# A change to a kernel

A Trainium2 kernel in raw Bass. Each change is traced through the code before it is run; then its result is given, and at the end why.

## The inputs

From the reference program:

~~~python
kernel_name = 'mk_seq_postln_d2_jaxref_r8_f0d519'
~~~

The reference program's inputs, by name, type and shape:

~~~text
L0_attn_x: float32 [4, 1024, 128]
L0_attn_in_proj_w: float32 [772, 128]
L0_attn_conv_w: float32 [512, 4]
L0_attn_conv_b: float32 [512]
L0_attn_dt_bias: float32 [4]
L0_attn_A_log: float32 [4]
L0_attn_D: float32 [4]
L0_attn_norm_w: float32 [256]
L0_attn_out_proj_w: float32 [128, 256]
L0_attn_gate_w: float32 [512, 128]
L0_attn_up_w: float32 [512, 128]
L0_attn_down_w: float32 [128, 512]
L0_attn_mixer_scale: float32 [128]
L0_attn_mlp_scale: float32 [128]
L0_ffn_W: float32 [8, 128, 128]
L0_ffn_b: float32 [8, 128]
L0_ffn_Wg: float32 [8, 128]
L0_ffn_bg: float32 [8]
L1_attn_ln_g: float32 [128]
L1_attn_ln_b: float32 [128]
L1_attn_w_qkv: float32 [128, 384]
L1_attn_b_qkv: float32 [384]
L1_attn_w_rel: float32 [8, 16]
L1_attn_w_out: float32 [128, 128]
L1_attn_b_out: float32 [128]
L1_ffn_w_gate: float32 [128, 8]
L1_ffn_c_fc: float32 [8, 128, 384]
L1_ffn_c_proj: float32 [8, 192, 128]
~~~

## The kernel

This version passes the check below. Parts that the changes do not touch are left out, as marked.

~~~python
from contextlib import ExitStack
import numpy as np
import concourse.bass as bass
from concourse import mybir
F32 = mybir.dt.float32
BF16 = mybir.dt.bfloat16
I32 = mybir.dt.int32
U32 = mybir.dt.uint32
ALU = mybir.AluOpType
ACT = mybir.ActivationFunctionType
AX = mybir.AxisListType
P = 128
D = 128
B = 4
L = 1024
NT = L // P
HALF = L // 2
HT = NT // 2
# ... lines 19 to 27 left out
TOPK = 2
HEADS = 16
HD = D // HEADS
QUAD = 4
HALVES = 2 * HEADS // QUAD
# ... lines 33 to 37 left out
OWN_ROWS = len(PARTS) * HD
SCORE_ROWS = 2 * OWN_ROWS
QUADS = HEADS // 4
SHIFT_PARTS = 2
LEAD = 6
PAIRS_IN_SUMS = {1: 2, 2: 3, 3: 4, 4: 5, 5: 6, 6: 7}
MAXIMA_IN_SUMS = {0: (0, 1), 2: (2,), 3: (3,), 4: (4,), 5: (5,), 6: (6,), 7: (7,)}
# ... lines 45 to 57 stand in the diff
RMS_EPS = float(np.finfo(np.float32).eps)
LN_EPS = 1e-5
EX_SLOTS = 3
FAR = float(1 << 20)
ROW = D + 2
# ... lines 63 to 65 left out
CONVOLVED = [i for i, (H, n) in enumerate(PROJECTED) if n < CONV_TILES]
N_PROJ = len(PROJECTED)
N_CONV = len(CONVOLVED)
EXPERT_BANKS = (6, 7), (4, 5), (6, 7), (6, 7), (6, 7), (4, 5), (6, 7), (5, 6)
# ... lines 70 to 85 left out
def position_tables():
# ... lines 87 to 93 left out
    rows = np.repeat(np.stack([key_direct, key_swapped]), HEADS, axis=1).astype(np.float32)
    return query.astype(np.float32), rows
def build(nc, t):
    with ExitStack() as ctx:
        def sb(name, shape, dt=F32):
            return ctx.enter_context(nc.sbuf_tensor(name, shape, dt))
        def dram(name, shape, dt=F32):
            return nc.dram_tensor(name, shape, dt, kind="Internal").ap()
        pos_q_rows = dram("pos_q_rows", [OWN_ROWS, L], BF16)
        pos_k_rows = dram("pos_k_rows", [OWN_ROWS, HEADS, L], BF16)
# ... lines 104 to 109 stand in the diff
        ident = sb("ident", [P, P])
        ident16 = sb("ident16", [P, P], BF16)
# ... lines 112 to 114 left out
        after = sb("after", [P, P])
# ... lines 116 to 142 left out
        b_v = sb("b_v", [P, D])
        w_proj = sb("w_proj", [P, D])
# ... lines 145 to 151 stand in the diff
        y1 = raw[:, 0:2, TAPS - 1:TAPS - 1 + L]
        xbc = M[:, 4108:8204].rearrange("p (f n) -> p f n", f=CONV_TILES)
# ... lines 154 to 161 left out
        AQ = M[0:SCORE_ROWS + SHIFT_PARTS, 0:8192].bitcast(BF16).rearrange("p (h n) -> p h n", h=HEADS)
        BK = M[0:SCORE_ROWS + SHIFT_PARTS, 8192:16384].bitcast(BF16).rearrange("p (h n) -> p h n", h=HEADS)
# ... lines 164 to 168 left out
        qrest = T[:, 1024:2048]
        qf = T[:, 6656:7680]
        kf = T[:, 7680:8704]
        krest = T[:, 8704:9728]
        q3 = T[:, 9728:11264].bitcast(BF16).rearrange("p (s n) -> p s n", s=3)
        k3 = T[:, 11264:12800].bitcast(BF16).rearrange("p (s n) -> p s n", s=3)
        vall = T[:, 12800:12800 + NT * VROW].rearrange("p (t n) -> p t n", t=NT)
        pos_tab = T[:, 0:2 * L].rearrange("p (s n) -> p s n", s=2)
        pos_q = T[:, 2 * L:2 * L + HD * L // P]
        pos_k = T[:, 3 * L:4 * L]
        rest_q = T[:, 4 * L:4 * L + HD * L // P]
        q_parts = k3[:, :, 0:HD * L // P]
# ... lines 181 to 188 stand in the diff
        x1 = sb("x1", [P, NT, D])
        xa = sb("xa", [P, NT, D])
        x2 = sb("x2", [P, NT, D])
        xn = sb("xn", [P, NT, D])
        xnT = sb("xnT", [P, L])
        o_num, o_den = x1[:].rearrange("p t d -> p (t d)"), xa[:].rearrange("p t d -> p (t d)")
# ... lines 195 to 199 left out
        mix_sq = sb("mix_sq", [P, NT])
        rstd_mix = sb("rstd_mix", [P, NT])
# ... lines 202 to 207 stand in the diff
        dtz = sb("dtz", [P, NT, SSM_HEADS])
        dtu = sb("dtu", [P, NT, SSM_HEADS])
# ... lines 210 to 262 left out
        ps = ctx.enter_context(nc.psum_tensor("ps", [P, 8, HALF], F32))
        def sem(name):
            return ctx.enter_context(nc.semaphore(name))
        S = type("Stages", (), {n: sem(n) for n in """
# ... lines 267 to 272 left out
            ln_var ln_rstd eps_added normed route_psum route_shift route_exp
            gsel_ready gT_psum gT_sb bias_psum experts_psum experts_used moe_added
# ... lines 275 to 286 stand in the diff
            sem(n) for n in "ex_tr ex_xT_ready ex_up ex_silu_ready ex_hid_ready ex_down ex_out_ready ex_ids_ready "
                            "all_scattered".split())
        ex_scattered = sem("ex_scattered0"), sem("ex_scattered1")
        res_loaded = [sem(f"res_loaded{b}") for b in range(B)]
        stored = sem("stored")
        fin_step, fin_summed, fin_var_ready, fin_rstd_ready, fin_shift_ready, fin_out, fin_half = (
# ... lines 293 to 299 stand in the diff
                self.eng, self.sem, self.n = eng, semaphore, 0
            def mark(self, ins):
                self.n += 1
                ins.then_inc(self.sem, 1)
                return self.n
            def wait(self, n):
                self.eng.wait_ge(self.sem, n)
            def link(self, ins):
                self.wait(self.mark(ins))
        def bank(i):
            return ps[:, i, :]
        def tiles4(i):
            return ps[:, i, :].rearrange("p (t d) -> p t d", t=HT)
        def per_tile(ap):
            return ap.unsqueeze(2).to_broadcast([P, ap.shape[1], D])
        def own(H):
            return slice(H * HT, (H + 1) * HT)
        def half(H):
            return slice(H * HALF, (H + 1) * HALF)
# ... lines 319 to 322 left out
        SB, STB = 0, 4
        def run_bank(N):
# ... lines 325 to 330 stand in the diff
        def mlp_bank(i):
            return 5 + (i + 2) % 3
# ... lines 333 to 361 left out
        def _(sp):
# ... lines 363 to 377 left out
            for n, (qp, kp) in enumerate(PARTS):
                sp.dma_start(pos_k_rows[HD * n:HD * n + HD].rearrange("d h n -> (d h) n"), q3[:, kp, :]).then_inc(S.pos_stored, 16)
            sp.wait_ge(S.zero_rows, 2)
            sp.dma_start(expert_in.rearrange("(p c) d -> p c d", p=P),
                         blank[:].unsqueeze(1).to_broadcast([P, E * CAPACITY // P, ROW])).then_inc(S.zero_filled, 16)
# ... lines 383 to 385 left out
            def store_rows(b):
# ... lines 387 to 398 left out
                sp.wait_ge(S.v_ready, 2 * b + 2)
                sp.dma_start(v_rows[b], vall.rearrange("p t n -> p (t n)")).then_inc(S.v_stored, 16)
            def rows_of_quad(b, g):
                heads = slice(QUAD * g, QUAD * g + QUAD)
                sp.dma_start(BK[0:OWN_ROWS, heads, :], k_rows[b, :, heads, :]).then_inc(rows_back[g], 16)
                sp.dma_start(AQ[0:OWN_ROWS, heads, :], q_rows[b, :, heads, :]).then_inc(rows_back[g], 16)
            def position_rows():
# ... lines 406 to 409 left out
                sp.dma_start(BK[SCORE_ROWS:SCORE_ROWS + SHIFT_PARTS].rearrange("p h (r n) -> p (h r) n", n=P),
                             ones16[0:SHIFT_PARTS].unsqueeze(1).to_broadcast([SHIFT_PARTS, HEADS * NT, P])).then_inc(S.pos_back, 16)
            def values_of(b):
                sp.dma_start(v_now[:, b % 2].rearrange("p t n -> p (t n)"), v_rows[b]).then_inc(v_back[b % 2], 16)
# ... lines 414 to 425 left out
            def shift_rows_back(N):
# ... lines 427 to 429 left out
                q, qh = (N % HALVES) // 2, N % 2
                sp.dma_start(AQ[SCORE_ROWS:SCORE_ROWS + SHIFT_PARTS, QUAD * q:QUAD * q + QUAD, qh * HALF:(qh + 1) * HALF],
                             shift_rows.rearrange("(s h q) n -> s h (q n)", s=SHIFT_PARTS, h=QUAD))\
                    .then_inc(S.shift_back, 16)
            def heads_move(N):
                b, n = N // HALVES, N % HALVES
# ... lines 436 to 447 stand in the diff
                    sp.wait_ge(S.rows_stored, ROW_STORES * B)
                    sp.wait_ge(S.v_stored, 16 * B)
                    for b in range(2):
                        values_of(b)
                if N % 2 == 0 and N >= 2:
                    b, g = (N - 2) // HALVES, ((N - 2) % HALVES) // 2
                    if b + 1 < B:
                        sp.wait_ge(S.st_psum, 32 * N)
                        rows_of_quad(b + 1, g)
                    if g == 0 and 1 <= b < B - 1:
                        sp.wait_ge(S.pv_done, NT * HALVES * b)
# ... lines 459 to 465 stand in the diff
                sp.dma_start(cproj[:, s], t["c_proj"][e].rearrange("(j p) n -> p j n", p=FFH)).then_inc(ex_loaded[s], 16)
# ... lines 467 to 469 left out
            sp.wait_ge(S.st_psum, 32 * B * HALVES)
# ... lines 471 to 485 left out
            for b in range(B):
# ... lines 487 to 489 left out
                else:
                    for H, done in enumerate(((fin_half, HT), (fin_out, NT * b + HT))):
                        sp.wait_ge(*done)
                        sp.dma_start(out_v[b][:, own(1 - H)], fin[:, b, own(1 - H)]).then_inc(stored, 16)
            sp.wait_ge(stored, 16 * (B + 1))
        @block.tensor
        def _(pe):
            def transposes(src, dst, done, n=HT):
                for i in range(n):
                    last = nc.tensor.transpose(tile(dst, i), src(i), ident[:])
                last.then_inc(done, 1)
            def tile(a, n):
                return a[:, n * P:(n + 1) * P]
# ... lines 503 to 510 left out
            def keep_clock(at, n):
                for _ in range(n):
                    mm(bank(at), ident16[:], ones16[:].unsqueeze(1).to_broadcast([P, HT, P]))
# ... lines 514 to 534 left out
            def project(b, i):
# ... lines 536 to 541 left out
                mm(bank(proj_bank(i)), tile(w_in, (n + 2) % 6), xinT[:, half(H)]).then_inc(S.proj_psum, 1)
# ... lines 543 to 619 left out
            def qkv(b):
                for i in range(2):
                    for H in range(2):
# ... lines 623 to 628 left out
                        mm(bank(((5, 7), (6, 5))[i][H]), tile(w_qkv, i), xnT[:, half(H)]).then_inc(S.qk_psum, 1)
# ... lines 630 to 640 left out
            def hidden(b, n):
# ... lines 642 to 648 left out
                mm(bank(mlp_bank(2 * n)), tile(w_gate, f), xnT[:, half(H)]).then_inc(S.mlp_psum, 1)
                if n >= 1:
                    pe.wait_ge(S.gate_silu, 2 * HID_TILES * b + n)
                mm(bank(mlp_bank(2 * n + 1)), tile(w_up, f), xnT[:, half(H)]).then_inc(S.mlp_psum, 1)
# ... lines 653 to 659 left out
            def rows_turned_moe(b):
                pe.wait_ge(S.hid_ready, 2 * HID_TILES * (b + 1))
                for H, to in enumerate((7, 5)):
                    pe.wait_ge(S.normed, 6 * b + H + 1)
                    if b >= 1:
                        pe.wait_ge(*((S.v_ready, 2 * b - 1), (S.k_ready, 2 * b))[H])
                    transposes(lambda i: x2[:, H * HT + i, :], bank(to), S.xT_psum)
            def route(to, w):
                for i in range(NT):
                    last = mm(bank(to)[:, E * i:E * i + E], tile(xnT, i), w[:])
                last.then_inc(S.route_psum, 1)
            def route0(b):
                pe.wait_ge(S.xnT_ready, turned("moe", b) + 2)
                pe.wait_ge(S.skip_sum, 2 * b + 2)
                if b >= 1:
                    pe.wait_ge(S.v_ready, 2 * b)
# ... lines 676 to 680 left out
            def expert_biases(b):
                pe.wait_ge(S.gT_sb, b + 1)
                for H in range(2):
                    mm(bank(4 + H), gT, b_exp[:, half(H)]).then_inc(S.bias_psum, 1)
# ... lines 685 to 696 left out
            def score_matmul(pair, kh):
                N, i = pair // 16, pair % 16
                b, n = N // HALVES, N % HALVES
                head, b0 = QUAD * (n // 2) + i // HT, SB + 2 * (i % 2)
# ... lines 701 to 704 left out
                q0 = (n % 2) * HALF + (i % HT) * P
# ... lines 706 to 794 left out
            def tbank():
                if tbank_turns[0]:
                    pe.wait_ge(S.tbank_free, tbank_turns[0])
                tbank_turns[0] += 1
            def evacuated(runs):
                if runs > 0:
                    pe.wait_ge(S.pv_evac, runs)
# ... lines 802 to 808 left out
            def weight_matmul(unit):
                N, u = unit // 32, unit % 32
                kt, head = u // QUAD, QUAD * ((N % HALVES) // 2) + u % QUAD
                if u == 0:
                    pe.wait_ge(S.shift_back, 16 * N + 16)
                if unit >= 2:
                    pe.wait_ge(S.p_ready, unit - 1)
                for c in range(COL_GROUPS):
                    k0 = kt * P + COLS * c
                    last = mm(bank(STB + unit % 2)[COLS * c:COLS * c + COLS], BK[:, head, k0:k0 + COLS], AQ[:, head, half(N % 2)])
                last.then_inc(S.st_psum, 1)
            def pv_burst(step, part):
                N, kt = step // NT, step % NT
                b, n = N // HALVES, N % HALVES
                if part == 0:
                    if kt == 0 and n == 0:
                        pe.wait_ge(v_back[b % 2], 16 * (b // 2) + 16)
                    if kt == 0:
                        pe.wait_ge(S.tbank_free, tbank_turns[0])
                        evacuated(N - 1)
# ... lines 829 to 838 stand in the diff
                    last.then_inc(S.pv_done, 1)
            def heads_projected(b, H, to):
                pe.wait_ge(S.heads_ready, 2 * b + H + 1)
                for i in range(HT):
                    for c in range(COL_GROUPS):
                        last = mm(tile(bank(to), i)[quadrant(c)], columns(tile(xnT, H * HT + i), c), w_proj[:])
                last.then_inc(S.proj_out, 1)
            def kept_turned(b, H, to):
                pe.wait_ge(S.normed, 6 * B + 2 * b + H + 1)
                transposes(lambda i: kept(b)[:, H * HT + i, :], bank(to), S.xT_psum)
            def route1(b, to):
# ... lines 850 to 853 left out
                last.then_inc(S.route_psum, 1)
# ... lines 855 to 861 left out
            def after_attention(b, n, kt):
                to = spare_bank(n)
# ... lines 864 to 880 left out
            pe.wait_ge(S.v_ready, 2 * B)
# ... lines 882 to 886 left out
            for step in range(NT * HALVES * B):
                N, kt = step // NT, step % NT
                b, n = N // HALVES, N % HALVES
                unit, pair = QUAD * step, 16 + LEAD + 2 * step
                for part in range(PV_PARTS):
                    if step >= BURST_LAG:
                        pv_burst(step - BURST_LAG, part)
                    weight_matmul(unit + 2 * part)
                    if part == 0 and kt == SHIFT_AT and N < B * HALVES - 1:
                        shift_transpose(N + 1)
                    if part == 0 and b >= 1:
                        after_attention(b - 1, n, kt)
                    if pair < 16 * HALVES * B:
                        score_pair(pair + part)
                    weight_matmul(unit + 2 * part + 1)
            for step in range(NT * HALVES * B - BURST_LAG, NT * HALVES * B):
                for part in range(PV_PARTS):
# ... lines 904 to 912 stand in the diff
            route1(B - 1, 4)
            rank_sums(B - 1, 5)
# ... lines 915 to 966 left out
        def _(act):
            def tile(a, n):
                return a[:, n * P:(n + 1) * P]
# ... lines 970 to 974 left out
            def xnT_free(kind, b):
# ... lines 976 to 983 left out
                elif kind == "moe":
                    act.wait_ge(S.route_psum, b + 1)
                    act.wait_ge(S.experts_psum, 2 * E * (b + 1))
                else:
                    act.wait_ge(S.route_psum, B + b + 1)
            def evac_T(kind, b, banks, **affine):
                xnT_free(kind, b)
                for H in range(2):
                    act.wait_ge(S.xT_psum, turned(kind, b) + H + 1)
                    func = ACT.Identity if affine else ACT.Copy
                    nc.scalar.activation(xnT[:, half(H)], bank(banks[H]), func, **affine).then_inc(S.xnT_ready, 1)
# ... lines 995 to 1008 left out
            def evac_input(b):
                if b >= 1:
                    act.wait_ge(S.proj_psum, N_PROJ * b)
                for H, at in enumerate((TRB, SEGB)):
                    act.wait_ge(S.in_T_psum, 2 * b + H + 1)
                    nc.scalar.activation(xinT[:, half(H)], bank(at), ACT.Copy).then_inc(S.in_T, 1)
# ... lines 1015 to 1026 left out
            def evac_projection(b, i):
                H, n = PROJECTED[i]
                lo = H * HALF
# ... lines 1030 to 1036 left out
                else:
                    nc.scalar.activation(zg[:, n - CONV_TILES, half(H)], bank(proj_bank(i)), ACT.Silu).then_inc(S.proj_used, 1)
            def tap(b, j):
# ... lines 1040 to 1047 left out
                nc.scalar.activation(xbc[:, f, half(H)], raw[:, f, H * HALF:(H + 1) * HALF], ACT.Identity,
                                     scale=conv_w[:, f, 0:1], bias=conv_b[:, f:f + 1]).then_inc(S.tap0, 1)
            def silu_conv(b, j):
                H, f = PROJECTED[CONVOLVED[j]]
                act.wait_ge(S.conv_done, N_CONV * b + j + 1)
                nc.scalar.activation(xbc[:, f, half(H)], xbc[:, f, half(H)], ACT.Silu).then_inc(S.xbc_ready, 1)
            def evac_queries(b):
                for H in range(2):
                    act.wait_ge(S.qk_psum, 4 * b + H + 1)
                    nc.scalar.activation(qf[:, half(H)], bank((5, 7)[H]), ACT.Identity,
                                         scale=float(HD) ** -0.5, bias=b_q[:]).then_inc(S.q_ready, 1)
            def cut_part(b, s):
# ... lines 1060 to 1064 left out
                nc.scalar.activation(q3[:, s, :], qf if s == 0 else qrest, ACT.Copy).then_inc(S.q_part, 1)
                act.wait_ge(*((S.k_ready, 2 * b + 2) if s == 0 else (S.k_rest, 2 * b + s)))
                nc.scalar.activation(k3[:, s, :], kf if s == 0 else krest, ACT.Copy).then_inc(S.k_part, 1)
# ... lines 1068 to 1075 left out
            def evac_gates(b):
                act.wait_ge(S.gT_psum, b + 1)
                nc.scalar.activation(gT, bank(5)[0:NT * E, 0:P], ACT.Copy).then_inc(S.gT_sb, 1)
            def chunk_copy(b, c):
# ... lines 1080 to 1085 left out
                nc.scalar.activation(btok[:, c % 2], bank(TRB)[:, 2 * P:3 * P], ACT.Copy).then_inc(S.btok_ready, 1)
# ... lines 1087 to 1171 left out
                    gated_squares(m, HT - 1)
                    mixed_squares(m, 0)
# ... lines 1174 to 1180 stand in the diff
                act.wait_ge(S.proj_out, 2 * b + H + 1)
                nc.scalar.activation(xnT[:, half(H)], bank(at), ACT.Copy).then_inc(S.xnT_ready, 1)
            def row_copies(b, k):
# ... lines 1184 to 1186 left out
                nc.scalar.activation(xrow[:, :, k, 0:D], kept(b), ACT.Copy).then_inc(S.x3_kept, 1)
            def after_attention(b, n, u):
                if n == 3 and u in (19, 31):
# ... lines 1190 to 1192 left out
                    act.sem_inc(S.tbank_free, 1)
# ... lines 1194 to 1199 left out
            for unit in range(32 * HALVES * B):
                N, u = unit // 32, unit % 32
                b, n = N // HALVES, N % HALVES
                act.wait_ge(S.st_psum, unit + 1)
                step = unit // QUAD
                if unit % QUAD == 0 and step >= PROB_SETS:
                    act.wait_ge(S.pv_done, step + 1 - PROB_SETS)
                nc.scalar.activation(prob[:, QUAD * (step % PROB_SETS) + unit % QUAD, :], bank(STB + unit % 2), ACT.Exp)\
                    .then_inc(S.p_ready, 1)
                if u == EVAC_PV_AT and N > 0:
                    evac_pv(N - 1)
# ... lines 1211 to 1216 stand in the diff
                row_copies(B - 1, k)
            route_exp(2 * B - 1)
            table_of(ACT.Silu, 0)
            def evac_rows(e):
# ... lines 1221 to 1223 left out
                nc.scalar.activation(ex_xT[:, e % 2], bank(7 * (e % 2)), ACT.Copy).then_inc(ex_xT_ready, 1)
# ... lines 1225 to 1239 left out
            for b in range(B):
                act.wait_ge(fin_shift_ready, b + 1)
                for i in range(NT if b < B - 1 else HT):
                    nc.scalar.activation(fin[:, b, i, :], tile(bank(SUM_BANKS[2 * b + i // HT]), i % HT), ACT.Identity,
                                         scale=fin_rstd[:, b % 2, i:i + 1],
                                         bias=fin_shift[:, b % 2, i:i + 1]).then_inc(fin_out, 1)
        @block.gpsimd
        def _(pool):
            g = nc.gpsimd
            pool_c = [0]
            def const(ins):
                pool_c[0] += 1
                ins.then_inc(S.consts, 1)
# ... lines 1253 to 1314 left out
            for m, p, q in SLOTS:
# ... lines 1316 to 1321 left out
                if m == 0:
                    g.memset(vall, 1.0).then_inc(S.v_blank, 1)
# ... lines 1324 to 1354 left out
            def bias_rows(b):
                pool.wait_ge(S.normed, 6 * b + 6)
                g.tensor_tensor(kept(b), kept(b), b_proj[:].unsqueeze(1).to_broadcast([P, NT, D]), ALU.add).then_inc(S.res_bias, 1)
# ... lines 1358 to 1364 stand in the diff
                    pool.wait_ge(S.scattered, 16 * NT * TOPK * b)
                g.tensor_scalar(xrow[:, :, k, D:D + 1], idsf[:, :, k:k + 1], float(L * TOPK * b), None, ALU.add)\
# ... lines 1367 to 1380 left out
            def normalised(b, H):
                nth = 6 * B + 2 * b + H
                pool.wait_ge(S.ln_rstd, nth + 1)
                for i in range(H * HT, (H + 1) * HT):
                    row = kept(b)[:, i, :]
                    ins = g.tensor_scalar(row, row, mv[:, 0, i, 0:1], rstd[:, 0, i:i + 1], ALU.subtract, ALU.mult)
                    if i % HT == HT - 1:
                        ins.then_inc(S.normed, 1)
                    else:
                        mine.mark(ins)
            def row_copies(b, k):
                pool.wait_ge(S.normed, 6 * B + 2 * b + 2)
                mine.wait(mine.n)
                g.tensor_copy(xrow[:, :, k, 0:D], kept(b)).then_inc(S.x3_kept, 1)
# ... lines 1395 to 1397 left out
            def places(b):
# ... lines 1399 to 1412 left out
                for k in range(TOPK):
                    last = mine.mark(g.tensor_scalar(slotf[:, k], idxf[:, :, k], float(CAPACITY), None, ALU.mult))
# ... lines 1415 to 1418 left out
                mine.mark(g.tensor_copy(xrow[:, :, :, D + 1], top8[:, :, 0:TOPK]))
# ... lines 1420 to 1422 left out
                cut_rest(B - 1, s)
            pool.wait_ge(S.w_late, LATE_LOADED)
# ... lines 1425 to 1430 stand in the diff
                    for H in range(2):
                        heads_scaled(b, H)
# ... lines 1433 to 1460 left out
        def _(dve):
# ... lines 1462 to 1485 left out
            def late_preparations():
                dve.wait_ge(S.w_late, LATE_LOADED)
                v.tensor_scalar(b_q[:], b_q[:], float(HD) ** -0.5, None, ALU.mult).then_inc(S.late_ready, 1)
# ... lines 1489 to 1515 left out
            def normalise(src, dst, H, kind, nth):
                dve.wait_ge(S.ln_rstd, nth + 1)
                for i in range(H * HT, (H + 1) * HT):
                    ins = v.tensor_scalar(dst[:, i, :], src[:, i, :], mv[:, kind, i, 0:1], rstd[:, kind, i:i + 1],
                                          ALU.subtract, ALU.mult)
                    if i % HT == HT - 1:
                        ins.then_inc(S.normed, 1)
                    else:
                        mine.mark(ins)
            def route_logits(nth, at, bias):
                dve.wait_ge(S.route_psum, nth + 1)
                src = bank(at)[:, 0:NT * E].rearrange("p (t e) -> p t e", t=NT)
                if bias is not None:
                    v.tensor_tensor(lg[:], src, bias[:].unsqueeze(1).to_broadcast([P, NT, E]), ALU.add).then_inc(S.route_shift, 1)
# ... lines 1530 to 1532 left out
            def route_shift(nth):
                mine.link(v.tensor_reduce(red[:], lg[:], AX.X, ALU.max))
                v.tensor_tensor(lg[:], lg[:], red[:].unsqueeze(2).to_broadcast([P, NT, E]), ALU.subtract).then_inc(S.route_shift, 1)
# ... lines 1536 to 1582 left out
            def convolve(b, j):
                H, f = PROJECTED[CONVOLVED[j]]
                dve.wait_ge(S.tap0, N_CONV * b + j + 1)
                lo = H * HALF
                out = xbc[:, f, lo:lo + HALF]
                for k in range(1, TAPS):
                    ins = v.scalar_tensor_tensor(out, raw[:, f, lo + k:lo + k + HALF], conv_w[:, f, k:k + 1], out,
# ... lines 1590 to 1592 left out
                    else:
                        ins.then_inc(S.conv_done, 1)
# ... lines 1595 to 1615 left out
            def chunk_scaled(b, c):
# ... lines 1617 to 1623 left out
                v.tensor_tensor(ytok[:, c % 2], bank(STUB)[:, D_INNER:2 * D_INNER].rearrange("p (h d) -> p h d", h=SSM_HEADS),
                                decay[:, 2, c].unsqueeze(2).to_broadcast([P, SSM_HEADS, SSM_DIM]), ALU.mult).then_inc(S.yt_ready, 1)
            def gate(b, pair):
# ... lines 1627 to 1631 left out
                cols = slice(2 * P * pair, 2 * P * pair + 2 * P)
# ... lines 1633 to 1636 left out
                v.tensor_tensor(zg[:, :, cols], zg[:, :, cols], y1[:, :, cols], ALU.mult).then_inc(S.gated, 1)
            def mix_variance(b, H):
                dve.wait_ge(S.mix_psum, 2 * b + H + 1)
                v.tensor_copy(mix_sq[:, own(H)], bank(STUB)[:, H * HT:H * HT + HT]).then_inc(S.mix_var, 1)
            def mix_norm(b, H):
# ... lines 1642 to 1645 left out
                for i in range(HT):
                    n = H * HT + i
                    ins = v.scalar_tensor_tensor(x1[:, n, :], tiles4(MIX_BANK[H])[:, i, :], rstd_mix[:, n:n + 1],
# ... lines 1649 to 1651 left out
                    else:
                        ins.then_inc(S.x1_ready, 1)
            def rms_apply(b, H):
# ... lines 1655 to 1657 left out
                v.tensor_tensor(x1n[:, own(H), :], x1[:, own(H), :], per_tile(rstd3[:, own(H)]), ALU.mult).then_inc(S.xn3, 1)
            def hidden(b, n):
# ... lines 1660 to 1664 left out
                v.tensor_tensor(hidT[:, f, half(H)], silu_g[:, n % 2], bank(mlp_bank(2 * n + 1)), ALU.mult).then_inc(S.hid_ready, 1)
# ... lines 1666 to 1670 left out
            def skip_sum(b, H):
                dve.wait_ge(S.res_sum, b + 1)
                dve.wait_ge(S.down_psum, 2 * b + H + 1)
                v.tensor_tensor(xa[:, own(H), :], xa[:, own(H), :], tiles4(5 + H), ALU.add).then_inc(S.skip_sum, 1)
# ... lines 1675 to 1682 left out
            def bias_added(b):
                dve.wait_ge(S.experts_used, 2 * E * b + 8)
                for H in range(2):
                    dve.wait_ge(S.bias_psum, 2 * b + H + 1)
                    v.tensor_tensor(x2[:, own(H), :], x2[:, own(H), :], tiles4(4 + H), ALU.add).then_inc(S.moe_added, 1)
            def experts_scaled(b, k):
# ... lines 1689 to 1698 left out
                for e in range(HT):
                    for w in range(2):
# ... lines 1701 to 1703 left out
                        ins = v.scalar_tensor_tensor(x2[:, i, :], tiles4(EXPERT_BANKS[k][w])[:, e, :],
# ... lines 1705 to 1708 left out
                        else:
                            ins.then_inc(S.experts_used, 1)
# ... lines 1711 to 1724 left out
            def evac_keys(b, H):
                dve.wait_ge(S.qk_psum, 4 * b + 2 + H + 1)
                v.tensor_scalar(kf[:, half(H)], bank((6, 5)[H]), b_k[:], None, ALU.add).then_inc(S.k_ready, 1)
            def evac_values(b, H):
                dve.wait_ge(S.v_psum, 2 * b + H + 1)
# ... lines 1730 to 1744 stand in the diff
                    dve.wait_ge(S.down_psum, 2 * min(b + 2, B))
                if s == 1:
# ... lines 1747 to 1864 left out
            def evac_shift(N):
                dve.wait_ge(S.shiftT_psum, N + 1)
                if N > 0:
                    dve.wait_ge(S.shift_stored, 16 * N)
                v.tensor_copy(shiftT[:], bank(run_bank(N))[0:SHIFT_PARTS * 16, 0:P // 2].bitcast(BF16)).then_inc(S.shiftT_sb, 1)
# ... lines 1870 to 1883 stand in the diff
                mine.link(v.tensor_tensor(kept(b)[:, own(H), :], kept(b)[:, own(H), :], tiles4(at), ALU.add))
            def ranked(b, at):
                dve.wait_ge(S.rank_psum, b + 1)
                mine.mark(v.tensor_copy(ranks[:].rearrange("p t e -> p (t e)"), bank(at)[:, 0:NT * E]))
                mine.link(v.tensor_copy(counts[:].rearrange("p t e -> p (t e)"), bank(at)[:, NT * E:2 * NT * E]))
# ... lines 1889 to 1905 left out
            def places_end(b):
                for k in range(TOPK):
                    last = mine.mark(v.scalar_tensor_tensor(slotf[:, k], idxf[:, :, k], float(CAPACITY), posk[:, k],
                                                            ALU.mult, ALU.add))
                last = mine.mark(v.tensor_scalar(fark[:], okk[:], -FAR, FAR, ALU.mult, ALU.add))
                mine.wait(last)
                if b >= 1:
                    dve.wait_ge(S.scattered, 16 * NT * TOPK * b)
                mine.link(v.tensor_copy(xrow[:, :, :, D + 1], top8[:, :, 0:TOPK]))
                v.tensor_tensor(slot[:], slotf[:], fark[:], ALU.add).then_inc(S.slot_ready, 1)
            def after_attention(b, n, i):
                at = spare_bank(n)
                if n == 0 and i in INVERSE_AT:
                    inverse(b, 1, INVERSE_AT.index(i))
                if n in (1, 2) and i == 9:
                    heads_added(b, n - 1, at)
                    dve.sem_inc(S.tbank_free, 1)
                if n in (1, 2) and i == 13:
                    moments(kept(b), range(HT * (n - 1), HT * (n - 1) + 2))
# ... lines 1925 to 1928 left out
                if n == 4 and i == 9:
                    route_logits(B + b, at, None)
                    dve.sem_inc(S.tbank_free, 1)
# ... lines 1932 to 1945 left out
                if n == 6 and i == 9:
                    ranked(b, at)
                    dve.sem_inc(S.ranked, 1)
                    dve.sem_inc(S.tbank_free, 1)
            for pair in range(16 + LEAD + 16 * HALVES * B):
                if EARLY_PAIRS <= pair < 16 * HALVES * B:
# ... lines 1952 to 1955 left out
                    evac_shift(0)
                if pair >= 16 + LEAD:
                    N, i = (pair - 16 - LEAD) // 16, (pair - 16 - LEAD) % 16
                    if i == EVAC_SHIFT_AT and N < HALVES * B - 1:
                        evac_shift(N + 1)
                    if N % HALVES == HALVES - 1 and i in INVERSE_AT:
# ... lines 1962 to 1971 stand in the diff
                statistics(kept(B - 1), H, 0)
            for H in range(2):
# ... lines 1974 to 2026 left out
def kernel(**inputs):
# ... lines 2028 to 2030 left out
    query, key = position_tables()
# ... lines 2032 to 2063 left out
~~~

## The check

Each version is built for the chip and then run in the instruction-level simulator with its race detector on. The run must end, and the outputs must be finite and agree with the reference within bounds. A version can fail by a data race, a semaphore race, a deadlock, NaN or inf, wrong values, a read of memory that it has not written, or a refusal by the build. The simulator fills memory that was never written with NaN and refuses most reads of bytes that still belong to an earlier tile.

## Change 1, to the kernel above

~~~diff
--- before.py
+++ after.py
@@ -45,13 +45,15 @@
 EARLY_PAIRS = 11
 SHIFT_AT = 6
 EVAC_SHIFT_AT = 11
-INVERSE_AT = 10, 12
+INVERSE_AT = 5, 7
 COLS = 32
 COL_GROUPS = P // COLS
 PV_PARTS = 2
 PV_COLS = HALF // PV_PARTS
-VPAIR = 3 * HD
-VROW = VPAIR * HEADS // 2
+VSTEP = HD + 1
+VROW = VSTEP * HEADS
+DEN_COLS = 64
+LAST_ROWS = QUAD * HD
 PROB_SETS = 4
 BURST_LAG = 2
 EVAC_PV_AT = QUAD * BURST_LAG - 1
@@ -104,6 +106,8 @@
         q_rows = dram("q_rows", [B, OWN_ROWS, HEADS, L], BF16)
         k_rows = dram("k_rows", [B, OWN_ROWS, HEADS, L], BF16)
         v_rows = dram("v_rows", [B, P, NT * VROW])
+        head_sums = dram("head_sums", [2, QUADS, P, HALF])
+        den_rows = [dram(f"den_rows{H}", [P, DEN_COLS]) for H in range(2)]
         shift_rows = dram("shift_rows", [SHIFT_PARTS * 16, P], BF16)
         expert_in = dram("expert_in", [E * CAPACITY, ROW])
         expert_out = dram("expert_out", [TOPK * B * L, D])
@@ -145,7 +149,7 @@
         b_proj = sb("b_proj", [P, D])
         rel_own = sb("rel_own", [P, 1])
         rel_other = sb("rel_other", [P, 1])
-        M_COLS, T_COLS = 16396, 14336
+        M_COLS, T_COLS = 16396, 13952
         space = sb("space", [P, M_COLS + T_COLS])
         M, T = space[:, 0:M_COLS], space[:, M_COLS:M_COLS + T_COLS]
         raw = M[:, 0:4108].rearrange("p (f n) -> p f n", f=CONV_TILES)
@@ -181,8 +185,9 @@
         rest_k = T[:, 5 * L:6 * L]
         prob = T[:, 0:8192].rearrange("p (s n) -> p s n", s=PROB_SETS * QUAD)
         v_now = T[:, 8192:8192 + 2 * NT * VROW].rearrange("p (s t n) -> p s t n", s=2, t=NT)
-        pv_sb = T[:, 11264:11776]
-        xrow = T[:, 11776:11776 + NT * TOPK * ROW].rearrange("p (t k d) -> p t k d", t=NT, k=TOPK)
+        den_c = T[:, 10496:10496 + 2 * DEN_COLS]
+        pv_sb = T[:, 10864:11376]
+        xrow = T[:, 11376:11376 + NT * TOPK * ROW].rearrange("p (t k d) -> p t k d", t=NT, k=TOPK)
         x3_all = sb("x3_all", [P, B * NT, D])
         fill = sb("fill", [P, E])
         xin = sb("xin", [P, 2, NT, D])
@@ -202,6 +207,7 @@
         ss = sb("ss", [P, NT])
         rstd3 = sb("rstd3", [P, NT])
         warm = sb("warm", [P, 2])
+        o_rec = sb("o_rec", [P, HT, QUAD])
         smax = sb("smax", [P, 2, 16])
         shift16 = sb("shift16", [P, SHIFT_PARTS, 16], BF16)
         shiftT = sb("shiftT", [SHIFT_PARTS * 16, P], BF16)
@@ -275,12 +281,12 @@
             qk_psum v_psum q_ready k_ready q_part k_part q_rest k_rest v_ready rows_stored v_stored dve_step
             pos_back rows_back0 rows_back1 rows_back2 rows_back3 v_back0 v_back1
             s_psum s_max shift_hi shift_cut shiftT_psum shiftT_sb shift_stored shift_back
-            st_psum p_ready pv_done pv_evac heads_moved0 heads_moved1 den_inverse heads_ready tbank_free
+            st_psum p_ready pv_done pv_evac sums_stored heads_moved den_loaded den_inverse den_spread heads_ready last_heads_step tbank_free
             proj_out res_bias x3_kept pick16_ready rank_psum slot_ready row_ids rows_leaving scattered rows_out picked ranked pool_step
             """.split()})
         x_loaded = [sem(f"x_loaded{s}") for s in range(2)]
         v_back = S.v_back0, S.v_back1
-        heads_moved = S.heads_moved0, S.heads_moved1
+        LAST_TURNED, LAST_RECIP, LAST_READY, LAST_BACK, LAST_IN = range(1, 6)
         rows_back = S.rows_back0, S.rows_back1, S.rows_back2, S.rows_back3
         ex_loaded = [sem(f"ex_loaded{s}") for s in range(EX_SLOTS)]
         ex_tr, ex_xT_ready, ex_up, ex_silu_ready, ex_hid_ready, ex_down, ex_out_ready, ex_ids_ready, all_scattered = (
@@ -293,7 +299,6 @@
             sem(n) for n in "fin_step fin_summed fin_var_ready fin_rstd_ready fin_shift_ready fin_out fin_half".split())
         SUM_BANKS = 0, 7, 1, 2, 3, 4, 5, 6
         N_CONSTS = 18
-        MOVED = 2 * QUAD * 16
         N_LATE = 4
         class Steps:
             def __init__(self, eng, semaphore):
@@ -325,6 +330,12 @@
             return 6 + N % 2
         def spare_bank(n):
             return 6 + (n + 1) % 2
+        def sums_stored(N):
+            return 16 * (N + 1 + 2 * (N // HALVES) + (N % HALVES == HALVES - 1))
+        def half_moved(b, H):
+            return 16 * (HALVES * b + (HALVES - 1 + H if (b, H) != (B - 1, 1) else HALVES - 2))
+        def inverted(b, H):
+            return P if (b, H) != (B - 1, 1) else P - LAST_ROWS
         MIX_BANK = OUTB, YB
         def proj_bank(i):
             return OUTB if i % 2 == 0 else YB
@@ -436,12 +447,27 @@
                 q, qh = n // 2, n % 2
                 sp.wait_ge(S.pv_evac, N + 1)
                 if b >= 1:
-                    sp.wait_ge(S.heads_ready, 2 * b)
-                for g in range(QUAD):
-                    f = HD * (QUAD * q + g)
-                    for i, to in enumerate((o_num, o_den) if g % 2 == 0 else (o_den, o_num)):
-                        sp.dma_start(to[f:f + HD, half(qh)], pv_sb[COLS * g + HD * i:COLS * g + HD * i + HD, :])\
-                            .then_inc(heads_moved[qh], 16)
+                    sp.wait_ge(S.heads_ready, 2 * b - 1 + qh)
+                sp.dma_start(head_sums[qh, q], pv_sb[:]).then_inc(S.sums_stored, 16)
+                sp.wait_ge(S.sums_stored, sums_stored(N))
+                if N > 0:
+                    sp.wait_ge(S.heads_moved, 16 * N)
+                rows = head_sums[qh, q].rearrange("(g r) n -> g r n", r=COLS)
+                sp.dma_start(o_num[QUAD * HD * q:QUAD * HD * (q + 1), half(qh)], rows[:, 0:HD, :]).then_inc(S.heads_moved, 16)
+            def denominators_gathered(b, H):
+                rows = slice(0, inverted(b, H))
+                heads = head_sums[H].rearrange("q (g r) n -> (q g) r n", r=COLS)[0:inverted(b, H) // HD, HD, :]
+                sp.dma_start(den_c[rows, DEN_COLS * H:DEN_COLS * (H + 1)], heads.rearrange("h (r n) -> h r n", n=DEN_COLS))\
+                    .then_inc(S.den_loaded, 16)
+            def denominators_spread(b, H):
+                rows = slice(0, inverted(b, H))
+                sp.wait_ge(S.den_inverse, 4 * b + 2 * H + 2)
+                sp.dma_start(den_rows[H][rows], den_c[rows, DEN_COLS * H:DEN_COLS * (H + 1)]).then_inc(S.sums_stored, 16)
+                sp.wait_ge(S.sums_stored, sums_stored(min(HALVES * b + HALVES - 2 + H, HALVES * B - 2)) + (32 if (b, H) == (B - 1, 1) else 16))
+                if b + H > 0:
+                    sp.wait_ge(S.den_spread, 16 * (2 * b + H))
+                heads = den_rows[H][rows].rearrange("(h r) n -> h (r n)", r=HD).unsqueeze(1)
+                sp.dma_start(o_den[rows, half(H)], heads.to_broadcast([inverted(b, H) // HD, HD, HALF])).then_inc(S.den_spread, 16)
             for N in range(B * HALVES):
                 shift_rows_back(N)
                 if N == 0:
@@ -459,7 +485,13 @@
                         values_of(b + 1)
                 if N >= 1:
                     heads_move(N - 1)
-            heads_move(B * HALVES - 1)
+                if N >= HALVES - 1 and N % HALVES in (HALVES - 1, 0):
+                    b, H = (N - 1) // HALVES, (N - 1) % 2
+                    denominators_gathered(b, H)
+                    if N == HALVES * B - 1:
+                        denominators_gathered(b, 1)
+                    denominators_spread(b, H)
+            denominators_spread(B - 1, 1)
             def expert_weights(e):
                 s = e % EX_SLOTS
                 sp.dma_start(cfc[:, s], t["c_fc"][e]).then_inc(ex_loaded[s], 16)
@@ -829,10 +861,9 @@
                     pe.wait_ge(S.p_ready, QUAD * step + QUAD)
                 q0 = part * PV_COLS
                 for g in range(QUAD):
-                    head = QUAD * (n // 2) + g
-                    lo = VPAIR * (head // 2) + HD * (head % 2)
-                    last = nc.tensor.matmul(bank(run_bank(N))[COLS * g:COLS * g + 2 * HD, q0:q0 + PV_COLS],
-                                            v_now[:, b % 2, kt, lo:lo + 2 * HD],
+                    lo = VSTEP * (QUAD * (n // 2) + g)
+                    last = nc.tensor.matmul(bank(run_bank(N))[COLS * g:COLS * g + VSTEP, q0:q0 + PV_COLS],
+                                            v_now[:, b % 2, kt, lo:lo + VSTEP],
                                             prob[:, QUAD * (kt % PROB_SETS) + g, q0:q0 + PV_COLS],
                                             start=kt == 0 and part == 0, stop=kt == NT - 1, skip_group_check=True)
                 if part == PV_PARTS - 1:
@@ -904,9 +935,13 @@
                     pv_burst(step, part)
             pe.wait_ge(S.s_max, 16 * HALVES * B)
             pe.wait_ge(S.p_ready, 32 * HALVES * B)
-            keep_clock(5, 16)
-            for H in range(2):
-                heads_projected(B - 1, H, 2 + H)
+            heads_projected(B - 1, 0, 2)
+            evacuated(HALVES * B)
+            transposes(lambda i: tile(pv_sb, i), bank(run_bank(HALVES * B - 1)), S.last_heads_step)
+            pe.wait_ge(S.last_heads_step, LAST_READY)
+            transposes(lambda i: x2[:, i, :], bank(1), S.last_heads_step)
+            pe.wait_ge(S.last_heads_step, LAST_IN)
+            heads_projected(B - 1, 1, 3)
             keep_clock(5, 16)
             for H in range(2):
                 kept_turned(B - 1, H, H)
@@ -1174,7 +1209,7 @@
             def evac_pv(N):
                 act.wait_ge(S.pv_done, NT * (N + 1))
                 if N > 0:
-                    act.wait_ge(heads_moved[(N - 1) % 2], MOVED * ((N - 1) // 2 + 1))
+                    act.wait_ge(S.sums_stored, sums_stored(N - 1))
                 nc.scalar.activation(pv_sb[:], bank(run_bank(N)), ACT.Copy).then_inc(S.pv_evac, 1)
             def evac_kept(b, H, at):
                 act.wait_ge(S.xT_psum, turned("post", b) + H + 1)
@@ -1211,6 +1246,9 @@
                 if b >= 1:
                     after_attention(b - 1, n, u)
             evac_pv(HALVES * B - 1)
+            act.wait_ge(S.route_psum, 2 * B - 1)
+            act.wait_ge(S.last_heads_step, LAST_BACK)
+            nc.scalar.activation(xnT[P - LAST_ROWS:P, half(1)], bank(1)[P - LAST_ROWS:P], ACT.Copy).then_inc(S.last_heads_step, 1)
             for H in range(2):
                 evac_kept(B - 1, H, H)
             for k in range(TOPK):
@@ -1358,7 +1396,8 @@
             def heads_scaled(b, H):
                 if H == 0:
                     pool.wait_ge(*((S.route_psum, B + b) if b >= 1 else (S.v_psum, 2 * B)))
-                pool.wait_ge(S.den_inverse, 4 * b + 2 * H + 2)
+                pool.wait_ge(S.heads_moved, half_moved(b, H))
+                pool.wait_ge(S.den_spread, 16 * (2 * b + H + 1))
                 g.tensor_tensor(xnT[:, half(H)], o_num[:, half(H)], o_den[:, half(H)], ALU.mult).then_inc(S.heads_ready, 1)
             def row_numbers(b, k):
                 if b >= 1:
@@ -1425,6 +1464,7 @@
             pool.wait_ge(S.v_stored, 16 * B)
             for b in range(B):
                 bias_rows(b)
+            for b in range(B):
                 for k in range(TOPK):
                     row_numbers(b, k)
                 if b + 1 < B:
@@ -1730,15 +1770,10 @@
                 dve.wait_ge(S.v_blank, 1)
                 if b >= 1:
                     dve.wait_ge(S.v_stored, 16 * b)
-                for odd in range(2):
-                    out = vall[:, own(H)].rearrange("p t (h n) -> p t h n", n=VPAIR)[:, :, :, 2 * HD * odd:2 * HD * odd + HD]
-                    heads = tiles4((7, 6)[H]).rearrange("p t (h o d) -> p t h o d", o=2, d=HD)[:, :, :, odd, :]
-                    bias = b_v[:].rearrange("p (h o d) -> p h o d", o=2, d=HD)[:, :, odd, :]
-                    ins = v.tensor_tensor(out, heads, bias.unsqueeze(1).to_broadcast([P, HT, HEADS // 2, HD]), ALU.add)
-                    if odd:
-                        ins.then_inc(S.v_ready, 1)
-                    else:
-                        mine.mark(ins)
+                out = vall[:, own(H)].rearrange("p t (h d) -> p t h d", h=HEADS)[:, :, :, 0:HD]
+                v.tensor_tensor(out, tiles4((7, 6)[H]).rearrange("p t (h d) -> p t h d", h=HEADS),
+                                b_v[:].rearrange("p (h d) -> p h d", h=HEADS).unsqueeze(1)
+                                .to_broadcast([P, HT, HEADS, HD]), ALU.add).then_inc(S.v_ready, 1)
             def cut_rest(b, s):
                 dve.wait_ge(S.q_part, 3 * b + s + 1)
                 if s == 0:
@@ -1870,14 +1905,26 @@
                 dve.wait_ge(S.shiftT_sb, N + 1)
                 dve.sem_inc(S.tbank_free, 1)
             def inverse(b, H, part):
-                dve.wait_ge(heads_moved[H], QUADS * MOVED * (b + 1))
-                cols = slice(H * HALF + part * PV_COLS, H * HALF + (part + 1) * PV_COLS)
-                v.reciprocal(o_den[:, cols], o_den[:, cols]).then_inc(S.den_inverse, 1)
+                rows, n = slice(0, inverted(b, H)), DEN_COLS // PV_PARTS
+                dve.wait_ge(S.den_loaded, 16 * (2 * b + H + 1))
+                cols = slice(H * DEN_COLS + part * n, H * DEN_COLS + (part + 1) * n)
+                v.reciprocal(den_c[rows, cols], den_c[rows, cols]).then_inc(S.den_inverse, 1)
             def heads_scaled(b, H):
                 if H == 0:
                     dve.wait_ge(S.route_psum, B + b)
-                dve.wait_ge(S.den_inverse, 4 * b + 2 * H + 2)
-                v.tensor_tensor(xnT[:, half(H)], o_num[:, half(H)], o_den[:, half(H)], ALU.mult).then_inc(S.heads_ready, 1)
+                rows = slice(0, inverted(b, H))
+                dve.wait_ge(S.heads_moved, half_moved(b, H))
+                dve.wait_ge(S.den_spread, 16 * (2 * b + H + 1))
+                v.tensor_tensor(xnT[rows, half(H)], o_num[rows, half(H)], o_den[rows, half(H)], ALU.mult).then_inc(S.heads_ready, 1)
+            def last_heads():
+                N = HALVES * B - 1
+                dve.wait_ge(S.last_heads_step, LAST_TURNED)
+                o4 = bank(run_bank(N)).rearrange("p (t h d) -> p t h d", t=HT, h=QUAD)
+                v.reciprocal(o_rec[:], o4[:, :, :, HD]).then_inc(S.last_heads_step, 1)
+                dve.wait_ge(S.last_heads_step, LAST_RECIP)
+                out = x2[:, 0:HT, P - LAST_ROWS:P].rearrange("p t (h d) -> p t h d", h=QUAD)
+                v.tensor_tensor(out, o4[:, :, :, 0:HD], o_rec[:].unsqueeze(3).to_broadcast([P, HT, QUAD, HD]),
+                                ALU.mult).then_inc(S.last_heads_step, 1)
             def heads_added(b, H, at):
                 dve.wait_ge(S.proj_out, 2 * b + H + 1)
                 dve.wait_ge(S.res_bias, b + 1)
@@ -1962,10 +2009,11 @@
                         inverse(N // HALVES, 0, INVERSE_AT.index(i))
                     if N >= HALVES:
                         after_attention(N // HALVES - 1, N % HALVES, i)
-            heads_scaled(B - 1, 0)
             for part in range(PV_PARTS):
                 inverse(B - 1, 1, part)
-            heads_scaled(B - 1, 1)
+            for H in range(2):
+                heads_scaled(B - 1, H)
+            last_heads()
             dve.wait_ge(S.slot_ready, B - 1)
             for H in range(2):
                 heads_added(B - 1, H, 2 + H)
~~~

### Trace

1. The diff, hunk by hunk.
- Constants: `INVERSE_AT` 10,12 → 5,7. `VROW` 192 → 144. New `VSTEP`=9, `DEN_COLS`=64, `LAST_ROWS`=32.
- DRAM: `head_sums`, `den_rows`.
- T: `T_COLS` 13952, new `den_c`, moved `pv_sb` and `xrow`. New SBUF `o_rec`.
- Semaphores: `sums_stored`, single `heads_moved`, `den_loaded`, `den_spread`, `last_heads_step`. Three helper counts.
- SP: `heads_move` rewritten, gathers and spreads added, last `heads_move` dropped.
- PE: 9-column V matmul, and a tail through banks 7 and 1.
- ACT: `evac_pv` wait, plus a tail copy into `xnT[96:128]`.
- Pool: `heads_scaled` waits, `bias_rows` hoisted.
- DVE: V evacuation, `inverse`, `heads_scaled`, `last_heads`.

2. Space in T.
- `vall` is 12800+1152=13952, exactly `T_COLS`.
- `v_now` ends at 8192+2304=10496, and `den_c` spans 10496..10624.
- `pv_sb` spans 10864..11376, and `xrow` is 11376+2080=13456.
- These four attention-phase views do not overlap. The space shrinks by 384 columns and `o_rec` adds 16.

3. Do the moved views hit live older data? `pv_sb` now reaches into `q3`. SP waits `rows_stored` before `values_of`, and PV, `pv_done` and `evac_pv` follow from `v_back`, so ACT's write is ordered. `xrow` now also covers part of `k3` slice 0. Pool waits `v_stored, 16 * B`, while the row stores and their waits lie in omitted lines 387 to 398. That point stays open and carries no weight.

4. V layout. The memset writes 1.0 and DVE fills 0:8 of each 9, so column 8 stays one. Head h sits at 9h, and `lo = VSTEP * (QUAD * (n // 2) + g)` agrees. The output covers partitions 32g..32g+8. Each g has its own quadrant, so `start` on part 0 clears that quadrant's bits over the whole bank, and part 1 overwrites. The Trainium skill's PSUM page gives exactly that bank × quadrant region. The numerator is in rows 0..7 and the denominator in row 8.

5. `sums_stored` counts. The order is store(0..6), spread store(0,0), store(7), spread store(0,1), store(8).
- The helper gives 7, 9 and 11 units of 16 for N=6, 7 and 8, as needed.
- For N=30 it is 31+6=37. Spread (3,0) waits 38 and (3,1) waits 37+2=39. SP waits after every one of these DMAs, so no two are in flight together.

6. `heads_moved`. SP waits `16 * N` before move N. `half_moved(0,0)`=7 moves (N=0..6), (0,1)=8, (3,0)=31, and (3,1)=30, which covers N=29. All are right. Reuse of `o_num` half qh waits `heads_ready` at 2b-1+qh, the reader of batch b-1 in the same half.

7. Can the earlier `INVERSE_AT` deadlock? DVE at (N=7, i=5) waits for the gather. The gather needs `pv_evac` 7, from ACT at u=7, step kt=1. DVE has handled pair 22+16N+5, and PE at kt=1 needs only pairs near 22+16N+3. PV burst 7 of the previous N is issued at kt=1. SP's iteration 7 needs the shift evacuated at (6, 11). At N=8, `st_psum` 256 is already reachable. No cycle forms. PE's `shift_back` for N=8 needs SP past spread (0,0), which needs DVE (7, i=7), also reachable.

8. `den_loaded`, early batches. Gather (0,0) is followed by spread (0,0), which waits `den_inverse` 2, and DVE posts that after `den_loaded` 16. Only then can gather (0,1) be issued. One gather is in flight at a time, so the wait `16 * (2 * b + H + 1)` is exact through (2,1), where the value is 96.

9. `den_loaded`, last batch. At N=31, b=3 and H=0. SP runs `denominators_gathered(b, H)`, then `if N == HALVES * B - 1: denominators_gathered(b, 1)`, and only then `denominators_spread(b, H)`. Does anything stand between the two gathers? `denominators_gathered` holds no wait, so both DMAs are in flight, each adding 16 to one semaphore that stands at 96. DVE in `inverse(3, 0, 0)` waits for 112. Gather (3,1) may supply some or all of those 16. The Trainium skill's DMA page says completion is not FIFO per issuing engine, and that two DMAs in flight on one semaphore can fill each other's count. DVE could then take the reciprocal of `den_c[:, 0:64]` before (3,0) has landed.

10. Does another wait protect that read? `inverse` has only the `den_loaded` wait, and `heads_moved` and `den_spread` are waited on later. `pv_evac` and `s_max` say nothing about this DMA. The next gather's own wait (128) is sound, since it needs both. By contrast spread (3,1) waits `den_spread` 112 before adding to it, so that twin semaphore is serialised and this one is not.

11. Gather and spread shapes. The source [16,8,64] goes to [128,64], [4,8,512] to [32,512], and broadcast [16,8,512] to [128,512]. Element counts and orders agree, since row 8h+r holds columns 64r.. of head h. Whether the builder wants equal shapes is not shown, and this leaves some risk of a refusal.

12. Tail. PE waits `pv_evac` 32 and transposes `pv_sb` into bank 7 (step 1). DVE takes the reciprocal of column 8 (2), then multiplies into `x2[:, 0:4, 96:128]` (3). PE transposes to bank 1 (4), and ACT copies partitions 96..127 (5). Each increment waits on its predecessor. `heads_scaled(3,1)` writes partitions 0..95 only. `route_psum` 7 frees `xnT`, and `kept_turned` reuses bank 1 after `LAST_IN`. These instructions are legal for their engines.

13. Pool hoist. `bias_rows(3)` waits `normed` 24, all from the first phase, and DVE's `res_bias` b+1 is met earlier than before. Nothing waits backward.

14. Weighing. Layout, counts, the DVE/SP order and the tail close. The unordered pair of gathers at N=31 is present on every schedule as a wait that two DMAs' increments can meet. The stale `den_c` read follows only on some timings. The forecast is therefore a semaphore race on `den_loaded` at 112. The remaining doubt is whether the detector counts one queue's DMAs as ordered.

Verdict before the run: it fails with a semaphore race (chance of passing: 27 in 100).

### Result

The version failed with a semaphore race.

~~~text
SemaphoreRace: DVE (I-24362) waits for semaphore $209 den_loaded >= 112, which can be met by SP (I-591) (incremented it to 112) and also by SP (I-592) (incremented it to 128): on hardware the wait may pass after either.
~~~

## Trying a fix

Step 9 found this fault: SP I-591 and I-592 are gathers (3,0) and (3,1), both adding to den_loaded $209 from 96, so DVE's wait for 112 has two sources. SP must see 112 before the second gather; the other gathers are already serialised.

~~~diff
--- before.py
+++ after.py
@@ -490,4 +490,5 @@
                     denominators_gathered(b, H)
                     if N == HALVES * B - 1:
+                        sp.wait_ge(S.den_loaded, 16 * (2 * b + 1))
                         denominators_gathered(b, 1)
                     denominators_spread(b, H)
~~~

With b = 3 the new wait is for 112, which only gather (3,0) can then supply, and gather (3,1) raises the count to 128 strictly afterwards. The wait follows its own DMA on SP and needs no other engine, so it adds no cycle. What remains is a fault hidden behind this one, above all the moved `xrow` over `k3` slice 0, whose ordering rests on left-out lines, or the new tail. Chance of passing: 82 in 100.

The patched version passed the check.

The pass confirms the cause and the forecast. The patch cures the fault: SP issues the second gather only after the first has completed, so the threshold of 112 has one source. It gives up the overlap of these two gathers, and nothing else of the change; a separate semaphore per half would keep that overlap. No other printed gather needs mending. The patched version was not run on a chip.

## Why change 1 failed

The deciding rule is in the Trainium skill's DMA page: two DMAs in flight on one semaphore can fill each other's count, and issue order on SP is not completion order. Before the change each half had its own semaphore, and `QUADS * MOVED * (b + 1)` counted every move of that half up to batch b; the next batch's moves waited for `heads_ready`. A chip could invert `den_c` values that had not landed (not run).

The trace in hindsight. The forecast was right, by the real cause. Step 9 decided it; step 10 correctly found no second wait guarding the read and `den_spread` serialised by its own wait. Step 3 argued that ACT's write of the moved `pv_sb` is ordered and left the moved `xrow` open because of left-out lines; the patched version keeps both placements, and the simulator found nothing there. Step 11's doubt about DMA shapes is settled for the build, since the patched version keeps those access patterns. The result also settles step 14's doubt: the checker did not count these two DMAs issued by SP as ordered.

To carry over. Where a wait counts only the first of two DMAs on one semaphore, check that the second is ordered after that wait or after the first DMA's completion, because otherwise the threshold for the first can be met by the second. An extra DMA in a loop's last trip can break an order that the earlier trips kept.
